# A change to a kernel

A Trainium2 kernel in raw Bass. Each change is traced through the code before it is run; then its result is given, and at the end why.

## The inputs

The reference program's inputs, by name, type and shape:

~~~text
x: float32 [128, 128, 64]
adj: float32 [128, 128, 128]
nodemask: float32 [128, 128]
L0_gnn_W1: float32 [128, 192]
L0_gnn_b1: float32 [192]
L0_gnn_W2: float32 [192, 64]
L0_gnn_b2: float32 [64]
L1_gnn_W0: float32 [64, 128]
L1_gnn_b0: float32 [128]
L1_gnn_W1: float32 [128, 128]
L1_gnn_b1: float32 [128]
L1_gnn_W2: float32 [128, 128]
L1_gnn_b2: float32 [128]
L1_gnn_Wout: float32 [128, 64]
L1_gnn_bout: float32 [64]
L2_gnn_weight: float32 [64, 64]
L2_gnn_bias: float32 [64]
L2_gnn_gamma: float32 [64]
L2_gnn_beta: float32 [64]
L3_gnn_t: float32 []
L3_gnn_W1: float32 [128, 64]
L3_gnn_b1: float32 [64]
L3_gnn_W2: float32 [64, 64]
L3_gnn_b2: float32 [64]
L3_gnn_E1: float32 [128, 64]
L3_gnn_be1: float32 [64]
L3_gnn_E2: float32 [64, 1]
L3_gnn_be2: float32 [1]
~~~

## The kernel

This version passes the check below. Parts that the changes do not touch are left out, as marked.

~~~python
import concourse.bass as bass
from concourse import mybir
from contextlib import ExitStack
F32 = mybir.dt.float32
F16 = mybir.dt.float16
I32 = mybir.dt.int32
ALU = mybir.AluOpType
ACT = mybir.ActivationFunctionType
AX = mybir.AxisListType
def gnn_stack_kernel(nc, a, out):
    B, N, F = a["x"].shape
    H = a["L0_gnn_W2"].shape[0]
    D1 = a["L1_gnn_W0"].shape[1]
    GS = 4
    NG = B // GS
    NI = NG // 2
    SU = 4
    SC = 2 * SU
    SS = 3
    SB = 2
    SW = 256
    MAXR = -(-N // SC)
    MINC = 2
    NC = MAXR - MINC
    MAXC = MAXR
    DIV, SH = 21846, 16
    EPS = 1e-5
    KEY = 257.0
    XC = 512
    NXC = B * F // XC
    GX = XC // F
    ctx = ExitStack()
    with ctx:
        def sb(name, shape, dt=F32):
            return ctx.enter_context(nc.sbuf_tensor(name, shape, dt))
        def sem(name):
            return ctx.enter_context(nc.semaphore(name))
# ... lines 38 to 90 left out
        CH = SC * N
# ... lines 92 to 95 left out
        def place(size):
            places[0] += size
            assert places[0] <= 2 * (B * F + 4 * XC)
            return work[:, places[0] - size:places[0]]
# ... lines 100 to 144 left out
        slots = ctx.enter_context(nc.psum_tensor("slot_banks", [N, 4 * 512], F32))
        bank = [slots[:, n * 512:(n + 1) * 512] for n in range(4)]
        bank += [ctx.enter_context(nc.psum_tensor(f"bank{n}", [N, 512], F32)) for n in range(4, 8)]
# ... lines 148 to 170 left out
        def row(ap, n):
            return ap.rearrange("(a n) -> a n", a=1)
        def spread(ap, n):
            return ap.unsqueeze(0).broadcast_to([N, n])
# ... lines 175 to 192 left out
        ALL_W = 16 * len(loads)
        def load_adj(eng, g, p):
            eng.dma_start(adj_in[:, p, :].rearrange("i (b j) -> i b j", j=N), adj_v[:, ds(GS * g, GS), :])\
               .then_inc(s_adj[p], 16)
        def layernorm_std(act, n):
            act.wait_ge(s_var64, n)
            nc.scalar.activation(std[:, :], var[:, :], ACT.Sqrt, bias=eps_col[:, 0:1], scale=1.0 / F)\
              .then_inc(s_std, 1)
# ... lines 201 to 216 left out
        def stats(b):
            return nc.vector.bn_stats(bn6[:, ds(b, 1), :].rearrange("p a t -> p (a t)"), x[:, ds(b * F, F)])
        with nc.Block() as block:
            @block.sync
            def _(sp):
                load_adj(sp, 0, 0)
                for n in range(4):
                    sp.dma_start(x3[:, 32 * n:32 * n + 32, :], x_v[:, 32 * n:32 * n + 32, :]).then_inc(s_x[n], 16)
                load_adj(sp, 1, 1)
                for dst, src in loads:
                    sp.dma_start(dst, src).then_inc(s_w, 16)
# ... lines 228 to 257 left out
            def _(act):
                for dst, src in loads0:
                    act.dma_start(dst, src).then_inc(s_w0, 16)
                act.wait_ge(s_const, 1)
                layernorm_std(act, 1)
            @block.tensor
            def _(pe):
                pe.wait_ge(s_const, 1)
                pe.wait_ge(s_w0, ALL_W0)
                nc.tensor.transpose(bank[0][:, 0:N], nm_in[:, :], ident[:, :]).then_inc(s_nmT, 1)
                pe.wait_ge(s_nm, 1)
                nc.tensor.matmul(bank[1][:, 0:B], ones[:, :], nm[:, :], start=True, stop=True).then_inc(s_cnt, 1)
# ... lines 270 to 273 left out
                def settled(ins):
                    steps[0] += 1
                    ins.then_inc(s_vstep, 1)
                    dve.wait_ge(s_vstep, steps[0])
# ... lines 278 to 280 left out
                def x_stats(n):
                    dve.wait_ge(s_x[n], 16)
                    for b in range(n * B // 4, (n + 1) * B // 4):
                        last = stats(b)
                    last.then_inc(s_bn, 1)
# ... lines 286 to 322 left out
        s_rows = sem("rows_per_candidate_made")
        s_sum = sem("rows_per_candidate_summed")
        s_nop = sem("slot_count_step")
        s_n = sem("slot_counts_ready")
        s_st = sem("first_host_rows_made")
        s_first = sem("first_host_rows_copied")
        s_host = sem("host_rows_ready")
# ... lines 330 to 350 left out
        s_hmT = sem("sum_transpose_copied")
        s_W2 = sem("layer0_update_made")
        s_x0 = sem("x_updated_layer0")
        s_bn0 = sem("layer1_stats_made")
        pT, pU, pSmall = bank[6][:, 0:2 * N], bank[7][:, 0:F], bank[7][:, F:F + GS * NC]
        pA3, pDeg, pH, pAC = bank[5], bank[4], bank[4], bank[6]
        def unit(pair, first, count):
            return slots[:, pair * SU * SW:(pair + 1) * SU * SW].rearrange("p (t c) -> p t c", c=SW)[:, first:first + count, 0:H]
        def known(v):
            return isinstance(v, int)
        def pe_adj(pe, g, p, use):
            pe.wait_ge(s_adj[p], use * 16 + 16)
            pe.wait_ge(s_hostT, g)
            pe.wait_ge(s_h, g + 1)
            for q in range(GS):
                last = nc.tensor.transpose(pA3[:, q * N:(q + 1) * N], adj_in[:, p, q * N:(q + 1) * N], ident[:, :])
            last.then_inc(s_adjTp, 1)
            for q in range(GS):
                last = nc.tensor.transpose(pH[0:F, q * N:(q + 1) * N], h0[:, q * F:(q + 1) * F], ident[:, :])
            last.then_inc(s_hTp, 1)
        def pe_rank(pe, g, p):
            pe.wait_ge(s_mask, g + 1)
            pe.wait_ge(s_hT, g + 1)
            nc.tensor.matmul(pA3[:, :], rankw[:, :], mask[:, p, :], start=True, stop=True)
            nc.tensor.matmul(pDeg[F:F + 1, :], ones16[:, 0:1], mask[:, p, :], start=True, stop=True)\
              .then_inc(s_rank, 1)
        def pe_degrees(pe, g, p):
            pe.wait_ge(s_mask, g + 1)
            pe.wait_ge(s_host, g)
            for q in range(GS):
                last = nc.tensor.matmul(pSmall[:, q:q + 1], mask[:, p, q * N:(q + 1) * N], ones16[:, 0:1],
                                        start=True, stop=True)
            last.then_inc(s_dc, 1)
        def pe_sum_rows(pe, g):
            pe.wait_ge(s_rows, g + 1)
            nc.tensor.matmul(pSmall, ones16[:, :], rows_or[:, :, :].rearrange("p q c -> p (q c)"),
                             start=True, stop=True).then_inc(s_sum, 1)
        def pe_first_rows(pe, g):
            pe.wait_ge(s_n, g + 1)
            nc.tensor.matmul(pSmall[:, 0:GS], before16[:, :], pieces[:, :], start=True, stop=True).then_inc(s_st, 1)
        def pe_rank_nodes(pe, g, p):
            pe.wait_ge(s_rs, g + 1)
            for q in range(GS):
                last = nc.tensor.matmul(pA3[:, q * N:(q + 1) * N], mask[:, p, q * N:(q + 1) * N], rankw[:, :],
                                        start=True, stop=True)
            last.then_inc(s_rkT, 1)
        def pe_host_ranks(pe, g, p):
            pe.wait_ge(s_rankT, g + 1)
            pe.wait_ge(s_host, g + 1)
            pe.wait_ge(s_deg, g + 1)
            for q in range(GS):
                cols = slice(q * N, (q + 1) * N)
                nc.tensor.matmul(pA3[:, cols], rankT[:, cols], host[:, p, cols], start=True, stop=False)
                nc.tensor.matmul(pA3[:, cols], ones16[0:1, :], row_slots[:, :], start=False, stop=True)
                last = nc.tensor.matmul(pH[:, cols], host[:, p, cols], ident16[:, :], start=True, stop=True)
            last.then_inc(s_hr, 1)
        def pe_ac(pe, b, g, p, q):
            pe.wait_ge(s_hT, g + 1)
            pe.wait_ge(s_hi, b)
            if not (known(b) and b < 4):
                pe.wait_ge(s_hmT, b - 3)
            nc.tensor.matmul(pAC[:, 0:2 * H], hT0[:, p, q * N:(q + 1) * N], wac[:, :], start=True, stop=True)\
              .then_inc(s_AC, 1)
        def pe_transpose_sum(pe, b, g, p, q):
            pe.wait_ge(s_hm, b + 1)
            pe.wait_ge(s_hostT, g + 1)
            if not (known(b) and b + 4 > B):
                pe.wait_ge(s_hi, b + 4)
            else:
                pe.wait_ge(s_hmT, b)
            part = hostT[:, p, q * N:(q + 1) * N]
            nc.tensor.matmul(pT[:, 0:N], hm[:, q % 2, 0:N], ident[:, :], start=True, stop=False, is_transpose=True)
            nc.tensor.matmul(pT[:, 0:N], hm2[:, q % 2, 0:N], part, start=False, stop=True)
            nc.tensor.matmul(pT[0:H - N, N:2 * N], hm[:, q % 2, N:H], ident[:, :], start=True, stop=False,
                             is_transpose=True)
            nc.tensor.matmul(pT[0:H - N, N:2 * N], hm2[:, q % 2, N:H], part, start=False, stop=True)\
              .then_inc(s_T, 1)
        def pe_update(pe, b, g, p, q):
            pe.wait_ge(s_hmT, b + 1)
            pe.wait_ge(s_deg, g + 1)
            pe.wait_ge(s_x0, b)
            if known(b) and b == 0:
                pe.wait_ge(s_n, 2)
            nc.tensor.matmul(pU, hmTa[:, q % 2, :], w2a[:, :], start=True, stop=False)
            nc.tensor.matmul(pU, hmTb[:, p, q * N:(q + 1) * N], w2b[:, :], start=False, stop=True).then_inc(s_W2, 1)
        def pe_seeds(pair, count, node, q):
            for t in range(0, count, SB):
                n = min(SB, count - t)
                for e, part in enumerate((ac_hi, ac_lo)):
                    nc.tensor.matmul(unit(pair, t, n), node, part[:, q, 0:H].unsqueeze(1).broadcast_to([N, n, H]),
                                     start=(e == 0), stop=False)
        def pe_gathers(pair, count, hot, q):
            for t in range(count):
                for e, part in enumerate((ac_hi, ac_lo)):
                    last = nc.tensor.matmul(unit(pair, t, 1), hot(t), part[:, q, H:2 * H].unsqueeze(1),
                                            start=False, stop=(e == 1 and (t % SB == SB - 1 or t == count - 1)))
            return last
        def pe_half(pe, k, q, at, cnt):
            pair = (q + k) % 2
            pe_seeds(pair, SU, ident16[:, :], q)
            if k == 0:
                pe.wait_ge(s_G, cnt)
            pe_gathers(pair, SU, lambda t: onehot[:, ds(at + (k * SU + t) * N, N)], q).then_inc(s_done[k], 1)
        def pe_slots(pe, b, g, u, q, regs, between):
            cnt, prev, pos = regs
            def next_chunk():
                pe.reg_mov(prev, cnt)
                pe.reg_add(cnt, cnt, 1)
                pe.reg_alu(pos, pos, CH, ALU.bitwise_xor)
                return pe.snap(pos, min_val=0, max_val=CH)
            pe.wait_ge(s_lo, b + 1)
            pe.wait_ge(s_n, g + 1)
            n = pe.value_load(chunks[0:1, ds(b, 1)], min_val=1, max_val=NC + 1)
            at = next_chunk()
            if not (known(b) and b == 0):
                pe.wait_ge(s_free[1], prev)
            pe_half(pe, 0, q, at, cnt)
            if not (known(b) and b == 0):
                pe.wait_ge(s_free2, b)
            pe_half(pe, 1, q, at, cnt)
            with pe.Fori(0, n):
                at = next_chunk()
                pe.wait_ge(s_free[0], prev)
                pe_half(pe, 0, q, at, cnt)
                pe.wait_ge(s_free[1], prev)
                pe_half(pe, 1, q, at, cnt)
            between()
            pe.wait_ge(s_host, g + 1)
            pe.wait_ge(s_free[0], cnt)
            pe_seeds(q % 2, SS, host[:, u, q * N:(q + 1) * N], q)
            pe.wait_ge(s_G2, b + 1)
            pe_gathers(q % 2, SS, lambda t: onehot2[:, t * N:(t + 1) * N], q).then_inc(s_done2, 1)
        def around(i, body, *more):
            for u in range(2):
                g = 2 * i + u
                for q in range(GS):
                    nxt = None if known(g) and g == NG - 1 else g + 1
                    body(8 * i + 4 * u + q, g, u, q, nxt, 1 - u, i if u == 0 else i + 1)
        def all_iterations(eng, body, prefetch_back_edge=False):
            around(0, body)
            with nc.Fori(1, NI - 1, engines=bass.OrderedEngineSet([eng.engine]),
                         hint_back_edge=prefetch_back_edge) as i:
                around(i, body)
            around(NI - 1, body)
        def group_of(b, g, u, q, back):
            r = q - back
            if 0 <= r < GS:
                return g, u, r
            return (g - 1, 1 - u, r + GS) if r < 0 else (g + 1, 1 - u, r - GS)
        def act_adj(act, g, p):
            act.wait_ge(s_adjTp, g + 1)
            nc.scalar.activation(adjT[:, ds(g * (GS * N), GS * N)], pA3[:, :], ACT.Copy)
            nc.scalar.activation(sgn[:, :], pA3[:, :], ACT.Sign).then_inc(s_sg, 1)
            act.wait_ge(s_sg, g + 1)
            nc.scalar.activation(mask[:, p, :], sgn[:, :], ACT.Relu).then_inc(s_mask, 1)
            act.wait_ge(s_hTp, g + 1)
            nc.scalar.activation(hT0[0:F, p, :], pH[0:F, :], ACT.Copy).then_inc(s_hT, 1)
        def act_h(act, g):
            act.wait_ge(s_hTp, g)
            for q in range(GS):
                last = nc.scalar.activation(h0[:, q * F:(q + 1) * F], x[:, ds((g * GS + q) * F, F)], ACT.Relu,
                                            bias=nmr[:, ds(g * GS + q, 1)], scale=rstd[:, ds(g * GS + q, 1)])
            last.then_inc(s_h, 1)
        def act_rank(act, g, p):
            act.wait_ge(s_rank, g + 1)
            for t in range(SC):
                last = nc.scalar.activation(rs[:, p, :, t, :], pA3[:, :].rearrange("p (q j) -> p q j", q=GS),
                                            ACT.Copy, bias=-float(t))
            last.then_inc(s_rs, 1)
        def act_rank_nodes(act, g):
            act.wait_ge(s_rkT, g + 1)
            act.wait_ge(s_first, g + 1)
            for q in range(GS):
                cols = slice(q * N, (q + 1) * N)
                last = nc.scalar.activation(rankT[:, cols], pA3[:, cols], ACT.Identity, bias=shift[:, q:q + 1])
            last.then_inc(s_rankT, 1)
        def act_host_ranks(act, g, p):
            act.wait_ge(s_hr, g + 1)
            nc.scalar.activation(ranks2[:, :], pA3[:, :], ACT.Copy)
            nc.scalar.activation(hostT[:, p, :], pH[:, :], ACT.Copy).then_inc(s_hostT, 1)
            act.wait_ge(s_hostT, g + 1)
            for t in range(SS):
                last = nc.scalar.activation(rs2[:, p, :, t, :], ranks2[:, :].rearrange("p (q j) -> p q j", q=GS),
                                            ACT.Copy, bias=-float(t))
            last.then_inc(s_rs2, 1)
        def act_degrees(act, g, p, updates):
            act.wait_ge(s_rank, g + 1)
            if updates is not None:
                act.wait_ge(s_W2, updates)
            nc.scalar.activation(hmTb[F:F + 1, p, :], pDeg[F:F + 1, :], ACT.Copy).then_inc(s_deg, 1)
        def act_ac(act, b, q):
            act.wait_ge(s_AC, b + 1)
            if not (known(b) and b < 2):
                act.wait_ge(s_lo, b - 1)
                act.wait_ge(s_pads, b - 1)
            nc.scalar.activation(ac32[:, q % 2, :], pAC[:, 0:2 * H], ACT.Copy)
            nc.scalar.activation(ac_hi[:, q, :], pAC[:, 0:2 * H], ACT.Copy).then_inc(s_hi, 1)
        def act_pads(act, b, g, p, q):
            act.wait_ge(s_n, g + 1)
            act.wait_ge(s_hi, b + 1)
            if not (known(b) and b < 4):
                act.wait_ge(s_free2, b - 3)
            nc.scalar.activation(pads[:, q, :], ac32[:, q % 2, 0:H], ACT.Relu,
                                 scale=neg_pad[:, p, q:q + 1]).then_inc(s_pads, 1)
        def act_sum(act, b, p, q):
            act.wait_ge(s_T, b + 1)
            nc.scalar.activation(hmTa[:, q % 2, :], pT[:, 0:N], ACT.Copy, scale=unscale[:, 0:1])
            nc.scalar.activation(hmTb[0:H - N, p, q * N:(q + 1) * N], pT[0:H - N, N:2 * N], ACT.Copy,
                                 scale=unscale[0:H - N, 0:1]).then_inc(s_hmT, 1)
        def dve_rows(dve, g):
            v = nc.vector
            dve.wait_ge(s_dc, g + 1)
            v.tensor_scalar(degp[:, :], pSmall[:, 0:GS], float(SS - 1), None, ALU.add).then_inc(s_nop, 1)
            dve.wait_ge(s_nop, 12 * g + 1)
            v.tensor_tensor(over[:, :, :], degp[:, :].unsqueeze(2).broadcast_to([N, GS, NC]),
                            cand[:, :].unsqueeze(1).broadcast_to([N, GS, NC]), ALU.subtract).then_inc(s_nop, 1)
            dve.wait_ge(s_nop, 12 * g + 2)
            v.tensor_scalar(over_i[:, :, :], over[:, :, :], float(SS - 1), float(DIV), ALU.max, ALU.mult)\
             .then_inc(s_nop, 1)
            dve.wait_ge(s_nop, 12 * g + 3)
            v.tensor_scalar(rows_i[:, :, :], over_i[:, :, :], SH, None, ALU.arith_shift_right).then_inc(s_nop, 1)
            dve.wait_ge(s_nop, 12 * g + 4)
            v.tensor_copy(rows_or[:, :, :], rows_i[:, :, :]).then_inc(s_rows, 1)
        def dve_counts(dve, g, p):
            v = nc.vector
            dve.wait_ge(s_sum, g + 1)
            v.tensor_scalar(over[:, :, :], pSmall.rearrange("p (q c) -> p q c", q=GS), float(N), None, ALU.is_gt)\
             .then_inc(s_nop, 1)
            dve.wait_ge(s_nop, 12 * g + 5)
            v.tensor_reduce(nfull[:, :], over[:, :, :], AX.X, ALU.add).then_inc(s_nop, 1)
            dve.wait_ge(s_nop, 12 * g + 6)
            v.tensor_scalar(chunks[:, ds(g * GS, GS)], nfull[0:1, :], 1.0, None, ALU.add)
            v.tensor_scalar(own[:, :], nfull[:, :], float(SC), float(SC * MINC), ALU.mult, ALU.add).then_inc(s_nop, 1)
            dve.wait_ge(s_nop, 12 * g + 7)
            v.tensor_tensor(left[:, :], degp[:, :], own[:, :], ALU.subtract).then_inc(s_nop, 1)
            dve.wait_ge(s_nop, 12 * g + 8)
            v.tensor_scalar(left_i[:, :], left[:, :], float(SS - 1), float(DIV), ALU.max, ALU.mult).then_inc(s_nop, 1)
            dve.wait_ge(s_nop, 12 * g + 9)
            v.tensor_scalar(pieces_i[:, :], left_i[:, :], SH, None, ALU.arith_shift_right).then_inc(s_nop, 1)
            dve.wait_ge(s_nop, 12 * g + 10)
            v.tensor_copy(pieces[:, :], pieces_i[:, :])
            v.scalar_tensor_tensor(out=pad[:, :], in0=pieces_i[:, :], scalar=-float(SS), in1=left[:, :],
                                   op0=ALU.mult, op1=ALU.add).then_inc(s_nop, 1)
            dve.wait_ge(s_nop, 12 * g + 11)
            v.tensor_scalar(neg_pad[:, p, :], pad[:, :], -float(SS - 1), 1.0 / SU, ALU.add, ALU.mult).then_inc(s_n, 1)
        def dve_first_rows(dve, g, p):
            dve.wait_ge(s_st, g + 1)
            dve.wait_ge(s_host, g)
            nc.vector.tensor_copy(start[:, :], pSmall[:, 0:GS])
            nc.vector.tensor_tensor(end[:, :], pSmall[:, 0:GS], pieces[:, :], ALU.add)
            nc.vector.scalar_tensor_tensor(out=shift[:, :], in0=pSmall[:, 0:GS], scalar=float(SS), in1=own[:, :],
                                           op0=ALU.mult, op1=ALU.subtract).then_inc(s_first, 1)
            dve.wait_ge(s_first, g + 1)
            for q in range(GS):
                nc.vector.tensor_scalar(host[:, p, q * N:(q + 1) * N], row16[:, :], start[:, q:q + 1], None, ALU.is_ge)
            for q in range(GS):
                last = nc.vector.tensor_scalar(past[:, q * N:(q + 1) * N], row16[:, :], end[:, q:q + 1], None, ALU.is_ge)
            last.then_inc(s_nop, 1)
            dve.wait_ge(s_nop, 12 * g + 12)
            nc.vector.tensor_tensor(host[:, p, :], host[:, p, :], past[:, :], ALU.subtract).then_inc(s_host, 1)
        def dve_onehot(dve, ranks, key, pos):
            dve.reg_alu(pos, pos, CH, ALU.bitwise_xor)
            at = dve.snap(pos, min_val=0, max_val=CH)
            nc.vector.tensor_scalar(onehot[:, ds(at, CH)], ranks.rearrange("p t j -> p (t j)"),
                                    slot_key[:, ds(key, 1)], None, ALU.is_equal).then_inc(s_G, 1)
        def dve_shared_onehot(dve, g, u, q):
            dve.wait_ge(s_rs2, g + 1)
            nc.vector.tensor_scalar(onehot2, rs2[:, u, q, :, :].rearrange("p t j -> p (t j)"),
                                    slot_key[:, 0:1], None, ALU.is_equal).then_inc(s_G2, 1)
        def dve_half(k, q, first):
            sums = acc[:, q, :].rearrange("p (t h) -> p t h", t=SU)
            before = pads[:, q, :].unsqueeze(1).broadcast_to([N, SU, H]) if first else sums
            nc.vector.scalar_tensor_tensor(out=sums, in0=unit((q + k) % 2, 0, SU), scalar=0.0, in1=before,
                                           op0=ALU.min, op1=ALU.add).then_inc(s_free[k], 1)
        def dve_slots(dve, b, g, u, q, regs, halfway, after):
            cnt, prev, pos, count_reg = regs
            n = dve.snap(count_reg, min_val=1, max_val=NC + 1)
            dve.reg_add(cnt, cnt, 1)
            dve.wait_ge(s_pads, b + 1)
            dve.wait_ge(s_done[0], cnt)
            dve_half(0, q, True)
            with dve.Fori(0, n) as c:
                dve_onehot(dve, rs[:, u, q, :, :], c + 1, pos)
                dve.reg_mov(prev, cnt)
                dve.reg_add(cnt, cnt, 1)
                dve.wait_ge(s_done[1], prev)
                dve.wait_ge(s_free[0], prev)
                dve_half(1, q, False)
                dve.wait_ge(s_done[0], cnt)
                dve.wait_ge(s_free[1], prev)
                dve_half(0, q, False)
            halfway()
            dve_shared_onehot(dve, g, u, q)
            dve.wait_ge(s_done[1], cnt)
            dve.wait_ge(s_free[0], cnt)
            dve_half(1, q, False)
            if not (known(b) and b == B - 1):
                g1, p1, q1 = group_of(b, g, u, q, -1)
                dve.wait_ge(s_rs, g1 + 1)
                dve_onehot(dve, rs[:, p1, q1, :, :], 0, pos)
                dve.wait_ge(s_n, g1 + 1)
                dve.reg_load(count_reg, chunks[0:1, ds(b + 1, 1)])
            if not (known(b) and b < 2):
                dve.wait_ge(s_hm, b - 1)
            dve.wait_ge(s_done2, b + 1)
            nc.vector.tensor_scalar(acc2[:, q % 2, :].rearrange("p (t h) -> p t h", t=SS), unit(q % 2, 0, SS),
                                    0.0, None, ALU.min).then_inc(s_free2, 1)
            after()
        def dve_update(dve, b):
            xb = x[:, ds(b * F, F)]
            dve.wait_ge(s_x0, b)
            dve.wait_ge(s_W2, b + 1)
            nc.vector.tensor_tensor(xb, pU, xb, ALU.add).then_inc(s_x0, 1)
            if not (known(b) and b == 0):
                stats(b - 1)
        def pool_low(pool, b, q):
            pool.wait_ge(s_hi, b + 1)
            nc.gpsimd.tensor_tensor(ac_lo[:, q, :], ac32[:, q % 2, :], ac_hi[:, q, :], ALU.subtract)\
              .then_inc(s_lo, 1)
        def pool_sum(pool, b, q):
            pool.wait_ge(s_free2, b + 1)
            nc.gpsimd.tensor_tensor(acc[:, q, 0:2 * H], acc[:, q, 0:2 * H], acc[:, q, 2 * H:4 * H], ALU.add)
            shared = acc2[:, q % 2, :]
            nc.gpsimd.tensor_tensor(shared[:, 0:H], shared[:, 0:H], shared[:, H:2 * H], ALU.add).then_inc(s_half, 1)
            pool.wait_ge(s_half, b + 1)
            nc.gpsimd.tensor_tensor(hm[:, q % 2, :], acc[:, q, 0:H], acc[:, q, H:2 * H], ALU.add)
            nc.gpsimd.tensor_tensor(hm2[:, q % 2, :], shared[:, 0:H], shared[:, 2 * H:3 * H], ALU.add).then_inc(s_hm, 1)
        with nc.Block() as block:
            @block.sync
            def _(sp):
                with sp.Fori(1, NI) as i:
                    for p in range(2):
                        sp.wait_ge(s_adjTp, 2 * i + p - 1)
                        load_adj(sp, 2 * i + p, p)
            @block.tensor
            def _(pe):
                regs = [pe.alloc_register(f"pe_{r}") for r in ("own_chunk", "own_chunk_before", "onehot_place")]
                pe.reg_mov(regs[0], 0)
                pe.reg_mov(regs[2], 0)
                pe_adj(pe, 0, 0, 0)
                pe_rank(pe, 0, 0)
                pe_degrees(pe, 0, 0)
                pe_ac(pe, 0, 0, 0, 0)
                pe_sum_rows(pe, 0)
                pe_ac(pe, 1, 0, 0, 1)
                pe_first_rows(pe, 0)
                pe_rank_nodes(pe, 0, 0)
                pe_host_ranks(pe, 0, 0)
                def step(b, g, u, q, nxt, p, use):
                    if nxt is not None:
                        if q == 0:
                            pe_adj(pe, nxt, p, use)
                        if q == 3:
                            pe_rank_nodes(pe, nxt, p)
                    if not (known(b) and b + 2 >= B):
                        pe_ac(pe, b + 2, *group_of(b, g, u, q, -2))
                    def between():
                        if not (known(b) and b < 1):
                            pe_transpose_sum(pe, b - 1, *group_of(b, g, u, q, 1))
                        if not (known(b) and b < 2):
                            pe_update(pe, b - 2, *group_of(b, g, u, q, 2))
                        if nxt is not None:
                            if q == 0:
                                pe_rank(pe, nxt, p)
                                pe_degrees(pe, nxt, p)
                            if q == 1:
                                pe_sum_rows(pe, nxt)
                            if q == 2:
                                pe_first_rows(pe, nxt)
                            if q == 3:
                                pe_host_ranks(pe, nxt, p)
                    pe_slots(pe, b, g, u, q, regs, between)
                all_iterations(pe, step)
                pe_transpose_sum(pe, B - 1, NG - 1, 1, 3)
                pe_update(pe, B - 2, NG - 1, 1, 2)
                pe_update(pe, B - 1, NG - 1, 1, 3)
            @block.scalar
            def _(act):
                act_h(act, 0)
                act_adj(act, 0, 0)
                act_h(act, 1)
                act_rank(act, 0, 0)
                act_degrees(act, 0, 0, None)
                act_ac(act, 0, 0)
                act_ac(act, 1, 1)
                act_pads(act, 0, 0, 0, 0)
                act_rank_nodes(act, 0)
                act_host_ranks(act, 0, 0)
                def step(b, g, u, q, nxt, p, use):
                    if nxt is not None:
                        if q == 0:
                            act_adj(act, nxt, p)
                        if q == 1:
                            act_rank(act, nxt, p)
                        if q == 2:
                            act_degrees(act, nxt, p, None if known(nxt) and nxt < 2 else GS * nxt - GS)
                    if not (known(b) and b + 2 >= B):
                        act_ac(act, b + 2, (q + 2) % GS)
                    if not (known(b) and b + 1 >= B):
                        act_pads(act, b + 1, *group_of(b, g, u, q, -1))
                    if q == 1 and not (known(g) and g + 2 >= NG):
                        act_h(act, g + 2)
                    if nxt is not None and q == 3:
                        act_rank_nodes(act, nxt)
                    if not (known(b) and b < 1):
                        act_sum(act, b - 1, *group_of(b, g, u, q, 1)[1:])
                    if nxt is not None and q == 3:
                        act_host_ranks(act, nxt, p)
                all_iterations(act, step)
                act_sum(act, B - 1, 1, 3)
            @block.vector
            def _(dve):
                regs = [dve.alloc_register(f"dve_{r}")
                        for r in ("own_chunk", "own_chunk_before", "onehot_place", "later_chunks")]
                dve.reg_mov(regs[0], 0)
                dve.reg_mov(regs[2], 0)
                dve_rows(dve, 0)
                dve_counts(dve, 0, 0)
                dve_first_rows(dve, 0, 0)
                dve.wait_ge(s_rs, 1)
                dve_onehot(dve, rs[:, 0, 0, :, :], 0, regs[2])
                dve.wait_ge(s_n, 1)
                dve.reg_load(regs[3], chunks[0:1, 0:1])
                def step(b, g, u, q, nxt, p, use):
                    def halfway():
                        if not (known(b) and b < 3):
                            dve_update(dve, b - 3)
                    def after():
                        if nxt is not None:
                            if q == 0:
                                dve_rows(dve, nxt)
                            if q == 1:
                                dve_counts(dve, nxt, p)
                            if q == 2:
                                dve_first_rows(dve, nxt, p)
                    dve_slots(dve, b, g, u, q, regs, halfway, after)
                all_iterations(dve, step, prefetch_back_edge=True)
                for b in range(B - 3, B):
                    dve_update(dve, b)
                dve.wait_ge(s_x0, B)
                stats(B - 1).then_inc(s_bn0, 1)
            @block.gpsimd
            def _(pool):
                pool_low(pool, 0, 0)
                pool_low(pool, 1, 1)
                def step(b, g, u, q, nxt, p, use):
                    if not (known(b) and b + 2 >= B):
                        pool_low(pool, b + 2, (q + 2) % GS)
                    pool_sum(pool, b, q)
                all_iterations(pool, step)
        s_hn1 = [sem(f"l1_h_normalised{u}") for u in range(2)]
        s_p1 = [sem(f"l1_stage_done{u}") for u in range(2)]
        s_c1 = [sem(f"l1_stage_copied{u}") for u in range(2)]
        s_t1 = [sem(f"l1_update_step{u}") for u in range(2)]
        s_bn1 = sem("layer2_stats_made")
        ST = 7
        s_one = sem("l1_ones_set")
        h1 = work[:, 0:4 * GS * (F + 1)].bitcast(F32).rearrange("p (u q f) -> p u q f", u=2, q=GS)
        aggT = work[0:F + 1, 4 * GS * (F + 1):4 * GS * (F + 1) + 4 * GS * N].bitcast(F32)\
            .rearrange("p (u j) -> p u j", u=2)
        def norm_h1(u, b, q):
            ins = nc.scalar.activation(h1[:, u, q, 0:F], x[:, ds((b + q) * F, F)], ACT.Relu,
                                       bias=nmr[:, ds(b + q, 1)], scale=rstd[:, ds(b + q, 1)])
            if q == GS - 1:
                ins.then_inc(s_hn1[u], 1)
        def l1_bank(u, st):
            return bank[4 * u + (2 if st == ST - 1 else st % 2)]
        def norm_graph(s_done, u, b, q, last):
            ins = nc.scalar.activation(hn[:, u, (q + 1) * F:(q + 2) * F], x[:, ds((b + q) * F, F)], ACT.Relu,
                                       bias=nmr[:, ds(b + q, 1)], scale=rstd[:, ds(b + q, 1)])
            if last:
                ins.then_inc(s_done, 1)
        def grp(u, i):
            return 2 * i + u
        with nc.Block() as block:
            @block.tensor
            def _(pe):
                turn = [pe.alloc_register(f"l1_turn{u}") for u in range(2)]
                for u in range(2):
                    pe.reg_mov(turn[u], 1)
                pe.wait_ge(s_w, ALL_W)
                pe.wait_ge(s_one, 1)
                with pe.Fori(0, NI) as i:
                    for st in range(ST):
                        for u in range(2):
                            ps = l1_bank(u, st)
                            b0 = GS * grp(u, i)
                            pe.wait_ge(s_c1[u], ST * i + st)
                            if st == 0:
                                pe.wait_ge(s_hn1[u], turn[u])
                                pe.reg_add(turn[u], turn[u], 1)
                            if st == 1:
                                last = nc.tensor.matmul(ps[:, :], l1w0[:, :], aggT[:, u, :], start=True, stop=True)
                            for q in range(GS if st != 1 else 0):
                                cols = slice(q * N, (q + 1) * N)
                                if st == 0:
                                    last = nc.tensor.matmul(ps[0:F + 1, cols], h1[:, u, q, :],
                                                            adjT[:, ds((b0 + q) * N, N)], start=True, stop=True)
                                elif st in (3, 5):
                                    last = nc.tensor.matmul(ps[:, cols], msg[:, u, cols],
                                                            adjT[:, ds((b0 + q) * N, N)], start=True, stop=True)
                                elif st in (2, 4):
                                    w = l1w1 if st == 2 else l1w2
                                    last = nc.tensor.matmul(ps[:, cols], hid[:, u, cols], w[:, :], start=True, stop=True)
                                else:
                                    last = nc.tensor.matmul(ps[:, q * F:(q + 1) * F], hid[:, u, cols], l1wo[:, :],
                                                            start=True, stop=True)
                            last.then_inc(s_p1[u], 1)
            @block.scalar
            def _(act):
                layernorm_std(act, 2)
                act.wait_ge(s_ln, 2)
                for u in range(2):
                    for q in range(GS):
                        norm_h1(u, GS * u, q)
                def group_pair(i, more):
                    for st in range(ST):
                        for u in range(2):
                            ps = l1_bank(u, st)
                            if st in (0, 1, 3, 5):
                                act.wait_ge(s_p1[u], ST * i + st + 1)
                            if st == 0:
                                nc.scalar.activation(aggT[:, u, :], ps[0:F + 1, :], ACT.Copy).then_inc(s_c1[u], 1)
                            elif st in (1, 3, 5):
                                nc.scalar.activation(hid[:, u, :], ps[:, :], ACT.Relu).then_inc(s_c1[u], 1)
                            elif more:
                                for q in {2: (0,), 4: (1,), 6: (2, 3)}[st]:
                                    norm_h1(u, GS * grp(u, i + 1), q)
                with act.Fori(0, NI - 1) as i:
                    group_pair(i, True)
                group_pair(NI - 1, False)
            @block.gpsimd
            def _(pool):
                nc.gpsimd.memset(h1[:, :, :, F:F + 1], 1.0).then_inc(s_one, 1)
            @block.vector
            def _(dve):
                dve.wait_ge(s_bn0, 1)
                layernorm_scales(dve, 2)
                dve.wait_ge(s_w, ALL_W)
                def pair_stats(i, first, count):
                    for e in range(first, first + count):
                        last = stats(2 * GS * i + e)
                    return last
                def group_pair(i, before):
                    for st in (2, 4):
                        for u in range(2):
                            dve.wait_ge(s_p1[u], ST * i + st + 1)
                            bias = l1b1 if st == 2 else l1b2
                            nc.vector.tensor_tensor(
                                msg[:, u, :].rearrange("p (q d) -> p q d", q=GS),
                                l1_bank(u, st)[:, :].rearrange("p (q d) -> p q d", q=GS),
                                bias[:, :].unsqueeze(1).broadcast_to([N, GS, D1]), ALU.add).then_inc(s_c1[u], 1)
                        if before is not None:
                            if st == 2:
                                for u in range(2):
                                    dve.wait_ge(s_t1[u], 2 * i)
                            last = pair_stats(before, 0 if st == 2 else GS, GS)
                            if st == 4:
                                last.then_inc(s_bn1, 1)
                    up3 = [upd[:, u, :].rearrange("p (q f) -> p q f", q=GS) for u in range(2)]
                    for u in range(2):
                        dve.wait_ge(s_p1[u], ST * i + ST)
                        nc.vector.tensor_tensor(up3[u], l1_bank(u, ST - 1)[:, 0:GS * F].rearrange("p (q f) -> p q f", q=GS),
                                                l1bo[:, :].unsqueeze(1).broadcast_to([N, GS, F]), ALU.add)\
                          .then_inc(s_c1[u], 1)
                    for u in range(2):
                        dve.wait_ge(s_c1[u], ST * i + ST)
                        nc.vector.tensor_tensor(up3[u], up3[u],
                                                nm[:, ds(GS * grp(u, i), GS)].unsqueeze(2).broadcast_to([N, GS, F]),
                                                ALU.mult).then_inc(s_t1[u], 1)
                    for u in range(2):
                        xg = x[:, ds(GS * grp(u, i) * F, GS * F)]
                        dve.wait_ge(s_t1[u], 2 * i + 1)
                        nc.vector.tensor_tensor(xg, xg, upd[:, u, :], ALU.add).then_inc(s_t1[u], 1)
                group_pair(0, None)
                with dve.Fori(1, NI) as i:
                    group_pair(i, i - 1)
                for u in range(2):
                    dve.wait_ge(s_t1[u], 2 * NI)
                pair_stats(NI - 1, 0, 2 * GS).then_inc(s_bn1, 1)
        s_hn2 = [sem(f"l2_h_normalised{u}") for u in range(2)]
        s_p2 = [sem(f"l2_stage_done{u}") for u in range(2)]
        s_c2 = [sem(f"l2_stage_copied{u}") for u in range(2)]
        s_q2 = [sem(f"l2_squares_made{u}") for u in range(2)]
        s_n2 = [sem(f"l2_row_sums_made{u}") for u in range(2)]
        with nc.Block() as block:
            @block.tensor
            def _(pe):
                with pe.Fori(0, NI) as i:
                    for st in range(2):
                        for u in range(2):
                            ps = bank[4 * u + st]
                            b0 = GS * grp(u, i)
                            if st > 0:
                                pe.wait_ge(s_c2[u], 2 * i + st)
                            if st == 0:
                                pe.wait_ge(s_hn2[u], i + 1)
                            for q in range(GS):
                                cols = slice(q * N, (q + 1) * N)
                                if st == 0:
                                    hq = hn[:, u, (q + 1) * F:(q + 2) * F]
                                    nc.tensor.matmul(ps[0:F, cols], hq, adjT[:, ds((b0 + q) * N, N)],
                                                     start=True, stop=False)
                                    last = nc.tensor.matmul(ps[0:F, cols], hq, ident[:, :], start=False, stop=True)
                                else:
                                    last = nc.tensor.matmul(ps[:, q * F:(q + 1) * F], hT[:, u, cols], l2w[:, :],
                                                            start=True, stop=True)
                            last.then_inc(s_p2[u], 1)
            @block.scalar
            def _(act):
                layernorm_std(act, 3)
                act.wait_ge(s_ln, 3)
                for u in range(2):
                    for q in range(GS):
                        norm_graph(s_hn2[u], u, GS * u, q, q == GS - 1)
                def group_pair(i, more):
                    if more:
                        for u in range(2):
                            act.wait_ge(s_p2[u], 2 * i + 1)
                            for q in range(GS):
                                norm_graph(s_hn2[u], u, GS * grp(u, i + 1), q, q == GS - 1)
                    for u in range(2):
                        b0 = GS * grp(u, i)
                        act.wait_ge(s_p2[u], 2 * i + 2)
                        nc.scalar.activation(y[:, ds(b0 * F, GS * F)], bank[4 * u + 1][:, 0:GS * F], ACT.Copy)
                        act.wait_ge(s_n2[u], i)
                        nc.scalar.activation(upd[:, u, :], bank[4 * u + 1][:, 0:GS * F], ACT.Square)\
                          .then_inc(s_c2[u], 1)
                with act.Fori(0, NI - 1) as i:
                    group_pair(i, True)
                group_pair(NI - 1, False)
            @block.vector
            def _(dve):
                dve.wait_ge(s_bn1, NI)
                layernorm_scales(dve, 3)
                with dve.Fori(0, NI) as i:
                    for u in range(2):
                        dve.wait_ge(s_p2[u], 2 * i + 1)
                        nc.vector.tensor_copy(hT[0:F, u, :], bank[4 * u][0:F, :]).then_inc(s_c2[u], 1)
                    for u in range(2):
                        dve.wait_ge(s_c2[u], 2 * i + 2)
                        nc.vector.tensor_reduce(ss[:, ds(GS * grp(u, i), GS)],
                                                upd[:, u, :].rearrange("p (q f) -> p q f", q=GS), AX.X, ALU.add)\
                          .then_inc(s_n2[u], 1)
# ... lines 995 to 1011 left out
        AHEAD = 3
        blk, block_mask = tmp[0:GX, 0, :], tmp[0:GX, 1, :]
        def yc(c):
            return y[:, ds(c * XC, XC)]
        def xc(c):
            return x[:, ds(c * XC, XC)]
        def g3(ap):
            return ap.rearrange("p (g f) -> p g f", f=F)
        def per_graph(t, c):
            return t[:, ds(c * GX, GX)].unsqueeze(2).broadcast_to([N, GX, F])
        def per_feature(t):
            return t.unsqueeze(1).broadcast_to([N, GX, F])
        def normalise(eng, ops, k):
            with eng.Fori(0, NXC // 2) as n:
                c = 2 * n + k
                ops.tensor_tensor(g3(yc(c)), g3(yc(c)), per_graph(ss, c), ALU.mult).then_inc(s_y[k], 1)
        def centre(eng, ops, k):
            with eng.Fori(0, NXC // 2) as n:
                c = 2 * n + k
                ops.tensor_tensor(g3(yc(c)), g3(yc(c)), per_feature(stat[:, 1, :]), ALU.subtract).then_inc(s_d[k], 1)
# ... lines 1032 to 1051 left out
                def settled(ins):
                    steps[0] += 1
                    ins.then_inc(s_vb, 1)
                    dve.wait_ge(s_vb, steps[0])
# ... lines 1056 to 1075 left out
                def scale(c):
                    v.tensor_tensor(g3(yc(c)), g3(yc(c)), per_feature(stat[:, 5, :]), ALU.mult).then_inc(s_ya, 1)
                def chunk_stats(c):
                    dve.wait_ge(s_xn[c % 2], c // 2 + 1)
                    for e in range(GX):
                        last = stats(c * GX + e)
                    last.then_inc(s_bn2, 1)
# ... lines 1083 to 1126 left out
                def shift_chunk(c):
                    pool.wait_ge(s_ya, c + 1)
                    g.tensor_tensor(g3(yc(c)), g3(yc(c)), per_feature(beta[:, :]), ALU.add).then_inc(s_yb, 1)
# ... lines 1130 to 1174 left out
                def group_pair(i, more):
                    for u in range(2):
                        act.wait_ge(s_p3[u], 3 * i + 2)
                        nc.scalar.activation(hT[0:F, u, :], bank[4 * u + 1][0:F, :], ACT.Tanh, bias=l3b1[:, 0:1])\
                          .then_inc(s_c3[u], 1)
                        if more:
                            for v, q in ((0, 0),) if u == 0 else ((0, 1), (0, 2), (0, 3), (1, 0), (1, 1), (1, 2), (1, 3)):
                                norm_graph(s_hn3[v], v, GS * grp(v, i + 1), q, q == GS - 1)
# ... lines 1183 to 1186 left out
            def _(dve):
                with dve.Fori(0, NI) as i:
                    for u in range(2):
                        dve.wait_ge(s_p3[u], 3 * i + 1)
                        nc.vector.tensor_copy(msg[:, u, :], bank[4 * u][:, :]).then_inc(s_c3[u], 1)
                    for u in range(2):
                        dve.wait_ge(s_p3[u], 3 * i + 3)
                        dve.wait_ge(s_out[u], 16 * i)
                        nc.vector.tensor_tensor(upd[:, u, :], bank[4 * u + 2][:, 0:GS * F],
                                                x[:, ds(GS * grp(u, i) * F, GS * F)], ALU.add).then_inc(s_c3[u], 1)
            @block.sync
            def _(sp):
                with sp.Fori(0, NI) as i:
                    for u in range(2):
                        sp.wait_ge(s_c3[u], 3 * i + 3)
                        sp.dma_start(out_v[:, ds(GS * grp(u, i), GS), :],
                                     upd[:, u, :].rearrange("p (q f) -> p q f", q=GS)).then_inc(s_out[u], 16)
                for u in range(2):
                    sp.wait_ge(s_out[u], 16 * NI)
_INS = ["x", "adj", "nodemask", "L0_gnn_W1", "L0_gnn_b1", "L0_gnn_W2", "L0_gnn_b2",
# ... lines 1207 to 1209 left out
_OUTS = [((128, 128, 64), "float32")]
def kernel(**inputs):
# ... lines 1212 to 1217 left out
    for name in _INS:
        v = _np.ascontiguousarray(inputs[name])
        arrays[f"in_{name}_dram"] = v
        args[name] = nc.dram_tensor(f"in_{name}_dram", v.shape, _mybir.dt.from_np(v.dtype), kind="ExternalInput").ap()
    outs = [nc.dram_tensor(f"out_{i}_dram", s, _mybir.dt.from_np(_np.dtype(d)), kind="ExternalOutput").ap()
# ... lines 1223 to 1227 left out
~~~

## The check

Each version is built for the chip and then run in the instruction-level simulator with its race detector on. The run must end, and the outputs must be finite and agree with the reference within bounds. A version can fail by a data race, a semaphore race, a deadlock, NaN or inf, wrong values, a read of memory that it has not written, or a refusal by the build. The simulator fills memory that was never written with NaN and refuses most reads of bytes that still belong to an earlier tile.

## Change 1, to the kernel above

~~~diff
--- before.py
+++ after.py
@@ -622,7 +622,7 @@
             before = pads[:, q, :].unsqueeze(1).broadcast_to([N, SU, H]) if first else sums
             nc.vector.scalar_tensor_tensor(out=sums, in0=unit((q + k) % 2, 0, SU), scalar=0.0, in1=before,
                                            op0=ALU.min, op1=ALU.add).then_inc(s_free[k], 1)
-        def dve_slots(dve, b, g, u, q, regs, halfway, after):
+        def dve_slots(dve, b, g, u, q, regs, halfway, late):
             cnt, prev, pos, count_reg = regs
             n = dve.snap(count_reg, min_val=1, max_val=NC + 1)
             dve.reg_add(cnt, cnt, 1)
@@ -640,22 +640,22 @@
                 dve.wait_ge(s_free[1], prev)
                 dve_half(0, q, False)
             halfway()
-            dve_shared_onehot(dve, g, u, q)
             dve.wait_ge(s_done[1], cnt)
             dve.wait_ge(s_free[0], cnt)
             dve_half(1, q, False)
+            dve_shared_onehot(dve, g, u, q)
             if not (known(b) and b == B - 1):
                 g1, p1, q1 = group_of(b, g, u, q, -1)
                 dve.wait_ge(s_rs, g1 + 1)
                 dve_onehot(dve, rs[:, p1, q1, :, :], 0, pos)
                 dve.wait_ge(s_n, g1 + 1)
                 dve.reg_load(count_reg, chunks[0:1, ds(b + 1, 1)])
+            late()
             if not (known(b) and b < 2):
                 dve.wait_ge(s_hm, b - 1)
             dve.wait_ge(s_done2, b + 1)
             nc.vector.tensor_scalar(acc2[:, q % 2, :].rearrange("p (t h) -> p t h", t=SS), unit(q % 2, 0, SS),
                                     0.0, None, ALU.min).then_inc(s_free2, 1)
-            after()
         def dve_update(dve, b):
             xb = x[:, ds(b * F, F)]
             dve.wait_ge(s_x0, b)
@@ -704,6 +704,11 @@
                             pe_rank_nodes(pe, nxt, p)
                     if not (known(b) and b + 2 >= B):
                         pe_ac(pe, b + 2, *group_of(b, g, u, q, -2))
+                    if nxt is not None:
+                        if q == 1:
+                            pe_sum_rows(pe, nxt)
+                        if q == 2:
+                            pe_first_rows(pe, nxt)
                     def between():
                         if not (known(b) and b < 1):
                             pe_transpose_sum(pe, b - 1, *group_of(b, g, u, q, 1))
@@ -711,12 +716,8 @@
                             pe_update(pe, b - 2, *group_of(b, g, u, q, 2))
                         if nxt is not None:
                             if q == 0:
+                                pe_degrees(pe, nxt, p)
                                 pe_rank(pe, nxt, p)
-                                pe_degrees(pe, nxt, p)
-                            if q == 1:
-                                pe_sum_rows(pe, nxt)
-                            if q == 2:
-                                pe_first_rows(pe, nxt)
                             if q == 3:
                                 pe_host_ranks(pe, nxt, p)
                     pe_slots(pe, b, g, u, q, regs, between)
@@ -773,9 +774,14 @@
                 dve.reg_load(regs[3], chunks[0:1, 0:1])
                 def step(b, g, u, q, nxt, p, use):
                     def halfway():
+                        if nxt is not None:
+                            if q == 1:
+                                dve.wait_ge(s_sum, nxt + 1)
+                            if q == 2:
+                                dve.wait_ge(s_st, nxt + 1)
                         if not (known(b) and b < 3):
                             dve_update(dve, b - 3)
-                    def after():
+                    def late():
                         if nxt is not None:
                             if q == 0:
                                 dve_rows(dve, nxt)
@@ -783,7 +789,7 @@
                                 dve_counts(dve, nxt, p)
                             if q == 2:
                                 dve_first_rows(dve, nxt, p)
-                    dve_slots(dve, b, g, u, q, regs, halfway, after)
+                    dve_slots(dve, b, g, u, q, regs, halfway, late)
                 all_iterations(dve, step, prefetch_back_edge=True)
                 for b in range(B - 3, B):
                     dve_update(dve, b)
~~~

### Trace

1. The diff, hunk by hunk.
   - `dve_slots`: the parameter `after` becomes `late`. `dve_shared_onehot` (writes `onehot2`, increments `s_G2`) moves below `dve_half(1, ...)`. The callback moves from behind the `s_free2` increment to in front of `wait_ge(s_done2, b + 1)`.
   - PE `step`: `pe_sum_rows` (q == 1) and `pe_first_rows` (q == 2) move from `between()` to before `pe_slots`. Both write `pSmall` in bank 7.
   - `between()`: at q == 0, `pe_degrees` (bank 7) now precedes `pe_rank` (banks 5 and 4).
   - DVE `halfway()`: new waits on `s_sum` (q == 1) and `s_st` (q == 2) before `dve_update(b - 3)`, which reads `pU`.
   - The callback is renamed `late` at its definition and at the call.

2. Names and operands. `late` is defined in `step` and passed to `dve_slots`, and no `after` remains there. No operand, shape or buffer is new, so engine and memory legality do not change. Space does not grow.

3. `onehot2` moved. Could the old reader still be busy? The PE reads it in `pe_gathers(q % 2, SS, ...)`, ending in `s_done2`. DVE passed `s_done2 >= b` at the end of step b-1, so the write at step b follows the read of step b-1. The PE waits `pe.wait_ge(s_G2, b + 1)` before its gather, and before that only needs `s_free[0] >= cnt`, given in the loop. DVE in turn needs `s_done[1] >= cnt`, which the PE gives before `between()`. No cycle arises.

4. Does q == 0 hang? At step 0, DVE reaches `late()` and `dve_rows(1)` waits `s_dc >= 2`. `pe_degrees` gives it inside `between()`, needing `s_mask >= 2` from `act_adj(1)` and `s_host >= 1` from the prologue. ACT needs `s_adjTp` and `s_hTp`, issued by `pe_adj` at the start of the step. None of these needs DVE to get past `late()`. The PE then finishes with `s_G2`, given before `late()`.

5. Do the early PE waits hang? At step 1 the PE waits `s_rows >= 2` before `pe_slots`; `dve_rows(1)` gives it in `late()` of step 0, with no dependence on step 1. At step 2, `s_n >= 2` comes from `dve_counts(1)` in `late()` of step 1, which needs `s_sum >= 2`, already issued. DVE's new waits in `halfway()` ask for increments the PE issues ahead of the chunk loop. A middle group, g = 10 with b = 41, repeats this with `s_rows >= 12`. In the last group `nxt` is None and all of it is skipped. The `s_nop` values keep their order: 4 in rows, 7 in counts, 1 in first rows.

6. Bank 7 at q == 0. The PE issues `pe_update(b - 2)`, then `pe_degrees`, then `pe_rank`. DVE's read in `dve_rows` waits on `s_dc`, carried by the last degree matmul. The skill's TensorE page has matmuls complete in program order, so the update write is finished too. The next PE write to bank 7 is `pe_sum_rows`, which waits `s_rows`, given after the `pSmall` read. This step is ordered in both directions.

7. Bank 7 at q == 1, first half. Could the early `pe_sum_rows` collide with a `pU` read? `pe_update(b - 3)` in step b-1 waited `s_x0 >= b - 3`, so `dve_update(b - 4)` had finished. `dve_update(b - 3)` in step b now follows `dve.wait_ge(s_sum, nxt + 1)`. The pending `pU` result is in other columns, and a `start` elsewhere in the bank clears bits, not data. The new waits cover this pair.

8. Bank 7 at q == 1, second half. Which PE write follows `pe_sum_rows`? It is `pe_update(b - 2)` in `between()` of the same step. It waits `s_hmT >= b - 1`, `s_deg`, and `s_x0 >= b - 2`. The last is met by `dve_update(b - 3)` in `halfway()`, before `late()`. Thereafter DVE runs `dve_half(1)`, the one-hots, and `dve_counts`, whose first operation reads `pSmall`, also bank 7. Does anything make that read wait for the update? `dve_counts` waits `s_sum`, incremented before the chunk loop; `s_done[1] >= cnt` also precedes `between()`; `s_rs` and `s_n` are older. Previously the callback followed `wait_ge(s_done2, b + 1)`, and that increment came after `between()` on the PE. That wait now follows `late()`. In the reverse direction, `pe_update` does not wait for `s_n` of this group, except at b' == 0. At b = 5, then, `pe_update(3)` and the read in `dve_counts(2)` have no order.

9. Bank 7 at q == 2, the first occurrence. At b = 1 there is no update, since `known(b) and b < 2`. At b = 2, the PE runs `pe_first_rows(1)` early, then `pe_update(0)` in `between()`, waiting `s_hmT >= 1`, `s_deg >= 1`, `s_x0 >= 0` and `s_n >= 2`. The last came at step 1. DVE at step 2 skips `dve_update`, then in `late()` runs `dve_first_rows(1)`, making three `pSmall` reads after `s_st >= 2`. `s_st` precedes `pe_update(0)` on the PE, and `s_first` is not awaited by it. No path runs through ACT either: `act_rank_nodes` waits `s_first` but belongs to step 3, and the first `act_sum` (for graph 0, step 1) precedes both accesses.

10. Is a same-bank pair with different columns really a fault? `pU` is `bank[7][:, 0:F]` and `pSmall` starts at column F, over the same partitions. The skill's PSUM page says a TensorE write and a VectorE read in one bank and quadrant collide even at disjoint columns, and that guarding must be by bank and quadrant. The kernel's own `if known(b) and b == 0: pe.wait_ge(s_n, 2)` has a purpose only for this bank, because the columns never overlap. It kept `pe_update(0)` away from the counts of step 1, but does not reach the first-rows read of step 2.

11. Remaining places. `host[:, p]` is rewritten at q == 2 for the next group; its last PE seed was in an earlier group, ended by an `s_done2` that DVE already awaited. `chunks` is written in `late()` by DVE for the next group, and both its readers wait `s_n`. `start` and `shift` are guarded by `s_host` and `s_rankT` chains as printed, and that order is untouched. These places do not fail first.

12. Weighing. No deadlock, illegal operand or unwritten read appears. Values would probably stay right if the two accesses happen not to coincide, because the columns differ. The unordered pair in bank 7, `pe_update(0)` against `dve_first_rows(1)` at b = 2, recurs at q == 1 and q == 2 in the later groups and is the first fault met. The forecast is a PSUM bank conflict reported by the race detector. The remaining doubt is whether the detector reports a pair that is unordered but may not overlap in simulated time.

Verdict before the run: it fails with a data race (chance of passing: 13 in 100).

### Result

The version failed with a data race.

~~~text
PsumBankConflict: PSUM bank conflict (core 0): DVE READ(bank7) and the earlier PE WRITE(bank7) both use PSUM bank 7, partitions 0-31, and nothing orders them: the earlier instruction is PE instruction #229 and engine DVE is only synchronized with PE instructions through #223.
Prior Instruction I-1003 :  PE Matmult out=[dt.float32@bank7_set:[[512, 128], [1, 64]]] in=[dt.float32@w2b_set:[[64, 65], [1, 64]], dt.float32@hmTb_set:[[1024, 65], [1, 128]]] start_tensor_calc=False stop_tensor_calc=True tile_size=(128, 128) tile_position=(0, 0)  update:S[layer0_update_made]++1
Current Instruction I-6493 : DVE TensorCopy wait:S[host_rows_ready]>=1 out=[dt.float32@start_set:[[4, 128], [1, 4]]] in=[dt.float32@bank7_set+64:[[512, 128], [1, 4]]] 
~~~

## Trying a fix

Steps 8 and 9 already found it. I-1003, PE #229 (`w2b`, `s_W2`), is `pe_update(0)`; I-6493 is the `start` copy in `dve_first_rows(1)`, waiting `s_host` at 1. DVE knows PE only through #223. The early callback needs an `s_W2` wait at q == 1 and q == 2.

~~~diff
--- before.py
+++ after.py
@@ -784,4 +784,6 @@
                     def late():
                         if nxt is not None:
+                            if q in (1, 2) and not (known(b) and b < 2):
+                                dve.wait_ge(s_W2, b - 1)
                             if q == 0:
                                 dve_rows(dve, nxt)
~~~

The update of graph b - 2 makes increment b - 1 of `s_W2`, so both reads now follow it. That update needs, among others, `s_x0` from `halfway()`, already past, and `s_hmT` from the previous ACT step; no cycle closes. The next PE write waits for `s_n` at q == 1, and for a later `s_x0` at q == 2. The step b = 1 has no update and skips the wait. A second bank conflict hidden by the first is the main doubt. Chance of passing: 87 in 100.

The patched version passed the check.

The run confirms that the `s_W2` wait orders the pair in the message and that no deadlock or further conflict was hidden behind it; the patched version was not run on a chip. The wait is real ordering, so it cures the fault. It gives up the overlap of `dve_counts` and `dve_first_rows` with `pe_update(b - 2)`, but both still run ahead of the `s_done2` wait. The q == 1 wait was not tested alone.

## Why change 1 failed

The rule that decides the case is on the Trainium skill's PSUM page: two engines have to be ordered by bank and quadrant, not by address. Before the change, `after()` followed `dve.wait_ge(s_done2, b + 1)`, and the PE raises `s_done2` behind `between()`, so that one wait covered the update. On a chip, that page says, an overlap raises `PSUM_COLLISION` and spoils reads.

The trace in hindsight. The forecast was right. Step 9 decided it, and step 10 supplied the bank rule. Step 3 is false where it says that the PE "only needs `s_free[0] >= cnt`" before its wait on `s_G2`: `between()` also waits, among others, on `s_hm`, `s_hi`, `s_hmT` and `s_x0`, and `pe.wait_ge(s_host, g + 1)` follows. Its finding of no cycle is not harmed by this. The result settles step 12's doubt about whether the detector reports an unordered pair. The failing run did not reach the q == 1 pair of step 8; in the patched version the `s_W2` wait orders it.

To carry over. When a PSUM read is moved ahead of a semaphore wait, or its producing matmul ahead of other matmuls, list every PE write to that bank, in the quadrants that are read, issued after the producer. Check that each is ordered against the read, even where the columns differ: either the reader waits for the write, or the write waits for the reader.
